# Placement of the two query–bias dot products on the vector engine during the first batch of the attention phase

A Trainium2 kernel in raw Bass, reviewed for correctness before it was run.

## The reference

~~~python
import numpy as np
import jax
import jax.numpy as jnp
def _softmax(x, axis=-1):
    return jax.nn.softmax(x, axis=axis)
def _gelu(x):
    return jax.nn.gelu(x, approximate=True)
def _silu(x):
    return jax.nn.silu(x)
def _sigmoid(x):
    return jax.nn.sigmoid(x)
def _layernorm(x, axis=-1, eps=1e-05):
    m = jnp.mean(x, axis=axis, keepdims=True)
    v = jnp.var(x, axis=axis, keepdims=True)
    return (x - m) / jnp.sqrt(v + eps)
def _scatter_add(tgt, idx, src, axis=0):
    return tgt.at[idx].add(src)
def _segment_sum(src, seg, n):
    return jax.ops.segment_sum(src, seg, n)
kernel_name = 'mk_xattn_ffn_d1_seqx_r4_dfd509'
def setup_inputs(seed: int=0):
    np.random.seed(seed)
    _w = jnp.asarray
    def _rec_inputs():
        import jax
        import jax.numpy as jnp
        _rk = jax.random.key(seed)
        x = -7.109e-05 + 0.9999 * jax.random.normal(jax.random.fold_in(_rk, 1), (8, 256, 1024), jnp.float32)
        _lenS = 256 - jax.random.randint(jax.random.fold_in(_rk, 7), (8,), 0, max(1, 256 // 4) + 1, jnp.int32)
        _lenS2 = 256 - jax.random.randint(jax.random.fold_in(_rk, 8), (8,), 0, max(1, 256 // 4) + 1, jnp.int32)
        _ctx_4096P = jax.random.normal(jax.random.fold_in(_rk, 11), (8, 16, 1024), jnp.float32)
        _ctx_4096c = jax.random.dirichlet(jax.random.fold_in(_rk, 511), 0.3 * jnp.ones((16,), jnp.float32), (8, 256))
        _ctx_4096t = jnp.einsum('bsk,bkd->bsd', _ctx_4096c, _ctx_4096P)
        _ctx_4096t = _ctx_4096t * jax.lax.rsqrt(jnp.mean(jnp.square(_ctx_4096t)) + 1e-12) * 0.953939
        ctx_4096 = -2.6191e-05 + 0.999952 * (_ctx_4096t + 0.3 * jax.random.normal(jax.random.fold_in(_rk, 611), (8, 256, 1024), jnp.float32))
        return (x, ctx_4096)
    x, ctx_4096 = _rec_inputs()
    def _L0_xattn_setup():
        import jax, jax.numpy as jnp
        import numpy as np
        TEXT_DIM = 1024
        FEATURE_DIM = 1024
        def _xavier_uniform(key, shape):
            fan_in, fan_out = (shape[1], shape[0])
            limit = float(np.sqrt(6.0 / (fan_in + fan_out)))
            return jax.random.uniform(key, shape, jnp.float32, -limit, limit)
        key = jax.random.key(seed)
        k1, k2, k3, k4 = jax.random.split(key, 4)
        text = jax.random.normal(k1, (8, 512, TEXT_DIM), jnp.float32)
        features = jax.random.normal(k2, (8, 144, FEATURE_DIM), jnp.float32)
        Wq = _xavier_uniform(k3, (FEATURE_DIM, TEXT_DIM))
        bq = jnp.zeros((FEATURE_DIM,), jnp.float32)
        Wk = _xavier_uniform(k4, (FEATURE_DIM, FEATURE_DIM))
        bk = jnp.zeros((FEATURE_DIM,), jnp.float32)
        return {'text': text, 'features': features, 'Wq': Wq, 'bq': bq, 'Wk': Wk, 'bk': bk}
    _L0_xattn_all = _L0_xattn_setup()
    _L0_xattn_in = {k: v for k, v in _L0_xattn_all.items() if k in ('Wq', 'bq', 'Wk', 'bk')}
    del _L0_xattn_all
    def _L0_ffn_setup():
        import jax, jax.numpy as jnp
        import numpy as np
        BLOCK = 64
        NF4_CODE = jnp.array([-1.0, -0.6961928009986877, -0.5250730514526367, -0.39491748809814453, -0.28444138169288635, -0.18477343022823334, -0.09105003625154495, 0.0, 0.07958029955625534, 0.16093020141124725, 0.24611230194568634, 0.33791524171829224, 0.44070982933044434, 0.5626170039176941, 0.7229568362236023, 1.0], dtype=jnp.float32)
        def dequant_nf4(q, absmax, shape):
            w = NF4_CODE[q.reshape(-1)]
            w = w.reshape(-1, BLOCK) * absmax[:, None]
            return w.reshape(shape)
        key = jax.random.key(seed)
        ks = jax.random.split(key, 7)
        HD, M = (1024, 3584)
        nblk = HD * M // BLOCK
        x = jax.random.normal(ks[0], (2, 512, HD), dtype=jnp.float32)
        gate_q = jax.random.randint(ks[1], (M, HD), 0, 16, dtype=jnp.int32)
        up_q = jax.random.randint(ks[2], (M, HD), 0, 16, dtype=jnp.int32)
        down_q = jax.random.randint(ks[3], (HD, M), 0, 16, dtype=jnp.int32)
        gate_absmax = jax.random.uniform(ks[4], (nblk,), dtype=jnp.float32) * 0.05
        up_absmax = jax.random.uniform(ks[5], (nblk,), dtype=jnp.float32) * 0.05
        down_absmax = jax.random.uniform(ks[6], (nblk,), dtype=jnp.float32) * 0.05
        return {'x': x, 'gate_q': gate_q, 'gate_absmax': gate_absmax, 'up_q': up_q, 'up_absmax': up_absmax, 'down_q': down_q, 'down_absmax': down_absmax}
    _L0_ffn_all = _L0_ffn_setup()
    _L0_ffn_in = {k: v for k, v in _L0_ffn_all.items() if k in ('gate_q', 'gate_absmax', 'up_q', 'up_absmax', 'down_q', 'down_absmax')}
    del _L0_ffn_all
    return {'x': x, 'ctx_4096': ctx_4096, 'L0_xattn_Wq': _L0_xattn_in['Wq'], 'L0_xattn_bq': _L0_xattn_in['bq'], 'L0_xattn_Wk': _L0_xattn_in['Wk'], 'L0_xattn_bk': _L0_xattn_in['bk'], 'L0_ffn_gate_q': _L0_ffn_in['gate_q'], 'L0_ffn_gate_absmax': _L0_ffn_in['gate_absmax'], 'L0_ffn_up_q': _L0_ffn_in['up_q'], 'L0_ffn_up_absmax': _L0_ffn_in['up_absmax'], 'L0_ffn_down_q': _L0_ffn_in['down_q'], 'L0_ffn_down_absmax': _L0_ffn_in['down_absmax']}
def reference(x, ctx_4096, L0_xattn_Wq, L0_xattn_bq, L0_xattn_Wk, L0_xattn_bk, L0_ffn_gate_q, L0_ffn_gate_absmax, L0_ffn_up_q, L0_ffn_up_absmax, L0_ffn_down_q, L0_ffn_down_absmax):
    import jax
    import jax.numpy as jnp
    def _L0_xattn_ref(text, features, Wq, bq, Wk, bk):
        import jax, jax.numpy as jnp
        import numpy as np
        TEXT_DIM = 1024
        FEATURE_DIM = 1024
        def _xavier_uniform(key, shape):
            fan_in, fan_out = (shape[1], shape[0])
            limit = float(np.sqrt(6.0 / (fan_in + fan_out)))
            return jax.random.uniform(key, shape, jnp.float32, -limit, limit)
        Q = jnp.einsum('btx,dx->btd', text, Wq) + bq
        K = jnp.einsum('bpx,dx->bpd', features, Wk) + bk
        scale = 1.0 / jnp.sqrt(jnp.asarray(K.shape[-1], K.dtype))
        scores = jnp.einsum('btd,bpd->btp', Q, K) * scale
        attn = jax.nn.softmax(scores, axis=-1)
        attended = jnp.einsum('btp,bpd->btd', attn, features)
        return attended
    def _L0_ffn_ref(x, gate_q, gate_absmax, up_q, up_absmax, down_q, down_absmax):
        import jax, jax.numpy as jnp
        import numpy as np
        BLOCK = 64
        NF4_CODE = jnp.array([-1.0, -0.6961928009986877, -0.5250730514526367, -0.39491748809814453, -0.28444138169288635, -0.18477343022823334, -0.09105003625154495, 0.0, 0.07958029955625534, 0.16093020141124725, 0.24611230194568634, 0.33791524171829224, 0.44070982933044434, 0.5626170039176941, 0.7229568362236023, 1.0], dtype=jnp.float32)
        def dequant_nf4(q, absmax, shape):
            w = NF4_CODE[q.reshape(-1)]
            w = w.reshape(-1, BLOCK) * absmax[:, None]
            return w.reshape(shape)
        HD = x.shape[-1]
        M = gate_q.shape[0]
        Wg = dequant_nf4(gate_q, gate_absmax, (M, HD))
        Wu = dequant_nf4(up_q, up_absmax, (M, HD))
        Wd = dequant_nf4(down_q, down_absmax, (HD, M))
        g = jnp.einsum('bsh,mh->bsm', x, Wg)
        u = jnp.einsum('bsh,mh->bsm', x, Wu)
        h = jax.nn.silu(g) * u
        return jnp.einsum('bsm,hm->bsh', h, Wd)
    x = x + _L0_xattn_ref(_layernorm(x, axis=-1), ctx_4096, L0_xattn_Wq, L0_xattn_bq, L0_xattn_Wk, L0_xattn_bk)
    x = x + _L0_ffn_ref(_layernorm(x, axis=-1), L0_ffn_gate_q, L0_ffn_gate_absmax, L0_ffn_up_q, L0_ffn_up_absmax, L0_ffn_down_q, L0_ffn_down_absmax)
    return x
_drawn_inputs = setup_inputs
def setup_inputs(seed=0):
    import zlib
    import numpy as np
    out = dict(_drawn_inputs(seed))
    spreads = {'L0_xattn_bq': (0.0, 0.423), 'L0_xattn_bk': (0.0, 0.8)}
    factors = {}
    for name, (base, spread) in spreads.items():
        noise = np.random.default_rng([zlib.crc32(name.encode()), seed]).standard_normal(out[name].shape)
        drawn = base * np.exp(spread * noise) if base else spread * noise
        out[name] = jnp.asarray(drawn.astype(out[name].dtype))
    for name, factor in factors.items():
        out[name] = (out[name] * factor).astype(out[name].dtype)
    return out
~~~

## The kernel before

This version passed the check below.

Parts that the change does not touch are left out, as marked.

~~~python
from contextlib import ExitStack
import numpy as np
import concourse.bass as bass
from concourse import mybir
ALU = mybir.AluOpType
ACT = mybir.ActivationFunctionType
AX = mybir.AxisListType
F32 = mybir.dt.float32
F16 = mybir.dt.float16
I32 = mybir.dt.int32
P = 128
BANK = 512
BATCH, SEQ, DIM = 8, 256, 1024
HID = 3584
QBLOCK = 64
TOK = BATCH * SEQ
KT = DIM // P
NT = TOK // P
TB = SEQ // P
CH = HID // P
KB = DIM // QBLOCK
MB = HID // QBLOCK
EPS = 1e-5
SCORE_SCALE = float(DIM) ** -0.5
X_SCALE = 1024.0
W_SCALE = 1024.0
H_BOUND_SCALE = 2.0 ** -5
A_BOUND = 2.0 ** 15
R_BOUND = 2.0 ** 15
K_BOUND = 2.0 ** 14
P_SCALE = 1024.0
TINY = 1e-15
RSQRT_SEED = 0x5F3759DF
NEWTON_STEPS = 3
ZERO_CODE = 7.0
FACTORS = [
# ... lines 37 to 44 left out
NF = len(FACTORS)
OPS = NF + 1
GU_EVENT = {0: (0, 0), 1: (0, 1), 2: (0, 2), 3: (0, 3), 8: (1, 0), 9: (1, 1), 10: (1, 2), 11: (1, 3)}
FIRST_GU_EVENT = {0: (0, 0), 1: (0, 1), 2: (0, 2), 3: (0, 3), 4: (1, 0), 6: (1, 1), 8: (1, 2), 10: (1, 3)}
DOWN_EVENT = {4: 0, 5: 1, 6: 2, 7: 3}
EVENTS = 12
PERIODS = CH // 2
FIRST_UNITS = 4
UNITS = 6 * CH
LEAD = 2
NBLK = TOK // BANK
Q_RING, P_RING = 3, 3
ROW_BANK, COL_BANK = 4, 3
EARLY_UNITS = 3
# ... lines 59 to 78 left out
PARTS = ((0, 0), (0, 1), (1, 0))
# ... lines 80 to 91 left out
class Units:
    def __init__(self, nc, stack):
        def sb(name, shape, dt):
            return stack.enter_context(nc.sbuf_tensor(name, shape, dt))
        def sem(name):
            return stack.enter_context(nc.semaphore(name))
# ... lines 98 to 163 left out
def xattn_ffn_kernel(nc, x, ctx, Wq, bq, Wk, bk, gate_q, gate_absmax, up_q, up_absmax, down_q, down_absmax, out):
    with ExitStack() as whole:
        def sb(name, shape, dt):
            return whole.enter_context(nc.sbuf_tensor(name, shape, dt))
# ... lines 168 to 187 left out
        t.ps = whole.enter_context(nc.psum_tensor("ps", [P, 8, BANK], F32))
        un = Units(nc, whole)
        with ExitStack() as attn:
            def sba(name, shape, dt):
                return attn.enter_context(nc.sbuf_tensor(name, shape, dt))
# ... lines 193 to 203 left out
def prepare(nc, t, un):
    with ExitStack() as st:
        def sb(name, shape, dt):
            return st.enter_context(nc.sbuf_tensor(name, shape, dt))
        def sem(name):
            return st.enter_context(nc.semaphore(name))
        ps, y = t.ps, t.y
        HALVES = DIM // BANK
        XQ = 4
# ... lines 213 to 231 left out
        s_acc, s_ahi, s_alo, s_top, s_topall, s_ain, s_self = (
            sem(n) for n in ("s_acc", "s_ahi", "s_alo", "s_top", "s_topall", "s_ain", "s_self"))
        first = [(n, 0, (n // 2, n % 2)) for n in range(EARLY_UNITS)]
        with nc.Block() as block:
            @block.sync
# ... lines 237 to 247 left out
            def _(act):
# ... lines 249 to 253 left out
                act.dma_start(bqk[:, 1, :], t.bk.rearrange("(k p) -> p k", p=P),
                              allow_slow_non_contiguous=True).then_inc(s_b, 16)
                for n, chunk, kind in first:
                    load_unit(nc, act, un, t, n, n % Q_RING, chunk, kind)
                for n, chunk, kind in first:
                    look_up(nc, act, un, n, n % P_RING, n % Q_RING, 16 * (n // Q_RING + 1), n % 2 == 0, range(OPS))
                act.wait_ge(s_ain, 1)
# ... lines 261 to 266 left out
            def _(pool):
# ... lines 268 to 274 left out
                pool.wait_ge(s_scales, 1)
                for n, chunk, kind in first:
                    scale_unit(nc, pool, un, t, n, n % P_RING, chunk, kind)
                pool.wait_ge(s_top, 2)
# ... lines 279 to 299 left out
            def _(dve):
# ... lines 301 to 324 left out
                nc.vector.tensor_scalar(top[:, 1:2], top[:, 1:2], TINY, None, ALU.max).then_inc(s_top, 1)
                for n, _, _ in first:
                    for _ in factors(nc, dve, un, n, n % P_RING, n % 2 == 0):
                        pass
# ... lines 329 to 375 left out
def attend(nc, t, un):
    with ExitStack() as st:
        def sb(name, shape, dt):
            return st.enter_context(nc.sbuf_tensor(name, shape, dt))
        def sem(name):
            return st.enter_context(nc.semaphore(name + "_a"))
# ... lines 382 to 389 left out
        R_RING = 4
        R32 = sb("R32", [P, R_RING, SEQ], F32)
        RT = sb("RT", [P, 2, KT, SEQ], F16)
# ... lines 393 to 405 left out
        s_xn, s_dot, s_t, s_xhi, s_xlo, s_kev, s_r, s_rev, s_scores, s_neg, s_probs = (
            sem(n) for n in ("s_xn", "s_dot", "s_t", "s_xhi", "s_xlo", "s_kev", "s_r", "s_rev", "s_scores", "s_neg", "s_probs"))
        s_pt, s_ptev, s_att, s_y, s_bn, s_stats, s_ln, s_bias, s_self = (
            sem(n) for n in ("s_pt", "s_ptev", "s_att", "s_y", "s_bn", "s_stats", "s_ln", "s_bias", "s_self"))
        HALVES = DIM // BANK
        XG = TB * HALVES
        ATT = TB * HALVES
        SCALE_AT = range(2, 2 + 2 * TB)
        PROBS_AT = 1
        KEYS_AT = range(4, 4 + XG)
        Y_GROUPS = HALVES * NT // NBLK
        Y_BETWEEN = 2
        X_FINISH = (1, 3)
        X_AT = (4, 2)
        UNIT_BANK = 6
# ... lines 421 to 426 left out
        LATER = {0: later[:2], BATCH - 1: later[2:]}
        FACTORS_AT = {0: (NF, 1, 2, 2), BATCH - 1: (3, 1, 1, 1)}
# ... lines 429 to 440 left out
        with nc.Block() as block:
# ... lines 442 to 458 left out
            def _(pool):
# ... lines 460 to 463 left out
                def step(b, parity):
                    first = isinstance(b, int) and b == 0
                    for o in range(KT):
                        pool.wait_ge(s_rev, KT * b + o + 1)
# ... lines 468 to 483 left out
            def _(pe):
# ... lines 485 to 529 left out
                def step(b, parity):
                    first = isinstance(b, int) and b == 0
                    last_one = isinstance(b, int) and b == BATCH - 1
                    if last_one:
# ... lines 534 to 536 left out
                    for o in range(KT):
                        wait(pe, s_rev, KT * b + o - 1)
                        if first and o == 1:
                            pe.wait_ge(s_bias, 1)
                        for k in range(KT):
                            for j, (a, c) in enumerate(PARTS):
                                last = nc.tensor.matmul(ps[:, 2 + o % 2, 0:SEQ], t.A[:, a, k, o * P:(o + 1) * P], xnT[:, c, k, :],
                                                        start=k == 0 and j == 0, stop=k == KT - 1 and j == len(PARTS) - 1)
                        last.then_inc(s_r, 1)
                        if o == PROBS_AT and not first:
                            turn_probs(b - 1)
                        if o == PROBS_AT and first:
                            for u in range(2, EARLY_UNITS):
                                turn_early(u)
                        if o in KEYS_AT:
                            turn_keys(b, o - KEYS_AT[0])
                    if first:
                        for g in range(len(X_FINISH)):
                            turn_x(b + 1, g)
# ... lines 556 to 582 left out
                finish(BATCH - 1, 1)
            @block.scalar
            def _(act):
                def x_hi(b, g):
                    act.wait_ge(s_t, 2 * XG * b + g + 1)
                    if isinstance(b, int) and b == BATCH and g == 0:
                        act.wait_ge(s_klo, TB * BATCH)
                    nc.scalar.copy(x_group(b, g)[1][0], ps[:, g % 2, :].rearrange("p (k t) -> p k t", k=4)).then_inc(s_xhi, 1)
                def step(b, parity):
                    first = isinstance(b, int) and b == 0
                    last_one = isinstance(b, int) and b == BATCH - 1
                    for o in range(KT):
                        act.wait_ge(s_r, KT * b + o + 1)
                        wait(act, s_rlo, KT * b + o - R_RING + 1)
                        nc.scalar.activation(R32[:, o % R_RING, :], ps[:, 2 + o % 2, 0:SEQ], ACT.Identity, scale=t.a_out[:, 0:1],
                                             bias=t.query_col[:, o:o + 1])
                        nc.scalar.activation(RT[:, 0, o, :], ps[:, 2 + o % 2, 0:SEQ], ACT.Identity, scale=t.a_out[:, 0:1],
                                             bias=t.query_col[:, o:o + 1]).then_inc(s_rev, 1)
                        if o in SCALE_AT:
                            i, hi = (o - SCALE_AT[0]) // 2, (o - SCALE_AT[0]) % 2 == 0
                            if hi:
                                act.wait_ge(s_kin, b + 1)
                                nc.scalar.activation(keys16[:, parity, 0, i, :], keys[:, i, :], ACT.Copy, scale=k_in[:, 0:1])
                            else:
                                nc.scalar.activation(keys[:, i, :], keys[:, i, :], ACT.Copy, scale=k_in[:, 0:1]).then_inc(s_khi, 1)
                        if o == PROBS_AT and not first:
                            turned_probs(b - 1)
                        if o == PROBS_AT and first:
                            for u in range(2, EARLY_UNITS):
                                keep_hi(nc, act, un, t, u, unit_dest(u)[0], unit_bank(u))
                        if o in KEYS_AT:
                            g = o - KEYS_AT[0]
                            i, h = g // HALVES, g % HALVES
                            act.wait_ge(s_t, 2 * XG * b + XG + g + 1)
                            nc.scalar.copy(keysT[:, 0, 4 * h:4 * h + 4, i * P:(i + 1) * P],
                                           ps[:, g % 2, :].rearrange("p (k t) -> p k t", k=4)).then_inc(s_kev, 1)
                        units = LATER.get(b, ()) if isinstance(b, int) else ()
                        for n in range(o * len(units), (o + 1) * len(units)):
                            u = units[n // OPS][0]
                            look_up(nc, act, un, u, u % P_RING, u % Q_RING, 16 * (u // Q_RING + 1), u % 2 == 0, (n % OPS,))
                        if last_one and o == 0:
                            keep_hi(nc, act, un, t, EARLY_UNITS, unit_dest(EARLY_UNITS)[0], unit_bank(EARLY_UNITS))
                    for g in range(len(X_FINISH)):
                        x_hi(b + 1, g)
                    for i in range(TB):
                        x_hi(b + 1, len(X_FINISH) + i)
                        act.wait_ge(s_neg, TB * b + i + 1)
                        nc.scalar.activation(probs[:, i, :], ps[:, 4 + i, 0:SEQ], ACT.Exp, bias=neg[:, i:i + 1],
                                             scale=exp_out[:, parity:parity + 1], accum_out=sums[:, i:i + 1]).then_inc(s_probs, 1)
                def turned_probs(b):
                    act.wait_ge(s_pt, b + 1)
                    nc.scalar.activation(probsT[:, 0, :, :].rearrange("p k t -> p (k t)"), ps[:, 4, :], ACT.Copy,
                                         scale=P_SCALE).then_inc(s_ptev, 1)
                for g in range(XG):
                    x_hi(0, g)
                    if g < 2:
                        keep_hi(nc, act, un, t, g, unit_dest(g)[0], unit_bank(g))
                act.wait_ge(s_bias, 1)
                batches(nc.scalar.Fori, step)
                x_hi(BATCH, XG)
                turned_probs(BATCH - 1)
                for g in range(XG + 1, Y_GROUPS):
                    x_hi(BATCH, g)
            @block.vector
            def _(dve):
                LINKS = 6 * TB + 2
                seen = [0]
                def link(b, op):
                    seen[0] += 1
                    op.then_inc(s_self, 1)
                    dve.wait_ge(s_self, LINKS * b + seen[0])
                ln_links = [0]
                def link_ln(op):
                    ln_links[0] += 1
                    op.then_inc(s_ln, 1)
                    dve.wait_ge(s_ln, ln_links[0])
                def normalise(b):
                    for i in range(TB):
                        if not isinstance(b, int) or b >= 1:
                            dve.wait_ge(s_t, 2 * XG * (b - 1) + HALVES * (i + 1))
                        nt = TB * b + i
                        nc.vector.tensor_scalar(xn[:, i, :], y[:, bass.ds(nt, 1), :].rearrange("p o d -> p (o d)"),
                                                t.mv[:, bass.ds(nt, 1), 0], t.rstd[:, bass.ds(nt, 1)],
                                                ALU.subtract, ALU.mult).then_inc(s_xn, 1)
                def bias_dots(b, parity):
                    for i in range(TB):
                        dve.wait_ge(s_xn, TB * b + i + 1)
                        wait(dve, s_dot, TB * b + i)
                        nc.vector.tensor_tensor_reduce(out=dump[:, :], in0=xn[:, i, :], in1=t.key_row[:, :], scale=1.0, scalar=0.0,
                                                       op0=ALU.mult, op1=ALU.add,
                                                       accum_out=dots[:, parity, i:i + 1]).then_inc(s_dot, 1)
                def x_lo(b, g):
                    hi, lo = x_group(b, g)[1]
                    dve.wait_ge(s_xhi, XG * b + g + 1)
                    nc.vector.tensor_tensor(lo, ps[:, g % 2, :].rearrange("p (k t) -> p k t", k=4), hi,
                                            ALU.subtract).then_inc(s_xlo, 1)
                def normalise_y(i):
                    if i >= 2:
                        dve.wait_ge(s_t, 2 * XG * BATCH + HALVES * (i - 1))
                    nc.vector.tensor_scalar(yn[:, i % 2, :], y[:, i, :], t.mv[:, i, 0:1], t.rstd[:, i:i + 1],
                                            ALU.subtract, ALU.mult).then_inc(s_xn, 1)
                def key_max(b):
                    dve.wait_ge(s_keys, 16 * (b + 1))
                    nc.vector.tensor_reduce(kmax[:, :], keys[:, :, :], axis=AX.XY, op=ALU.max,
                                            apply_absolute_value=True).then_inc(s_kmax, 1)
                def key_scales(b, parity):
                    seen[0] = 0
                    col = slice(parity, parity + 1)
                    dve.wait_ge(s_kall, b + 1)
                    link(b, nc.vector.tensor_scalar(kall[:, :], kall[:, :], TINY, None, ALU.max))
                    link(b, nc.vector.reciprocal(rk[:, :], kall[:, :]))
                    nc.vector.tensor_scalar(k_in[:, :], rk[:, :], K_BOUND, None, ALU.mult).then_inc(s_kin, 1)
                    nc.vector.tensor_scalar(score_out[:, col], kall[:, :], t.r_out[:, :], 1.0 / K_BOUND, ALU.mult, ALU.mult)
                    nc.vector.tensor_scalar(exp_out[:, col], kall[:, :], t.r_out[:, :], SCORE_SCALE / K_BOUND, ALU.mult, ALU.mult)
                    nc.vector.tensor_scalar(att_out[:, col], kall[:, :], 1.0 / (K_BOUND * P_SCALE), None, ALU.mult).then_inc(s_out, 1)
                def keys_lo(b, g):
                    i, h = g // HALVES, g % HALVES
                    dve.wait_ge(s_kev, XG * b + g + 1)
                    if g == XG - 1:
                        dve.wait_ge(s_klo, TB * (b + 1))
                    nc.vector.tensor_tensor(keysT[:, 1, 4 * h:4 * h + 4, i * P:(i + 1) * P],
                                            ps[:, g % 2, :].rearrange("p (k t) -> p k t", k=4),
                                            keysT[:, 0, 4 * h:4 * h + 4, i * P:(i + 1) * P], ALU.subtract).then_inc(s_ktlo, 1)
                def probs_lo(b):
                    dve.wait_ge(s_ptev, b + 1)
                    nc.vector.scalar_tensor_tensor(out=probsT[:, 1, :, :].rearrange("p k t -> p (k t)"), in0=ps[:, 4, :], scalar=P_SCALE,
                                                   in1=probsT[:, 0, :, :].rearrange("p k t -> p (k t)"),
                                                   op0=ALU.mult, op1=ALU.subtract).then_inc(s_ptlo, 1)
                def softmax(b, parity):
                    dve.wait_ge(s_dot, TB * (b + 1))
                    dve.wait_ge(s_out, b + 1)
                    wait(dve, s_y, ATT * b)
                    for i in range(TB):
                        x_lo(b + 1, len(X_FINISH) + i)
                        dve.wait_ge(s_scores, TB * b + i + 1)
                        link(b, nc.vector.reduce_max(mx[:, i:i + 1], ps[:, 4 + i, 0:SEQ], AX.X))
                        link(b, nc.vector.scalar_tensor_tensor(out=row[:, i:i + 1], in0=dots[:, parity, i:i + 1], scalar=1.0 / X_SCALE,
                                                               in1=t.bias_dot[:, :], op0=ALU.mult, op1=ALU.add))
                        link(b, nc.vector.scalar_tensor_tensor(out=top[:, i:i + 1], in0=mx[:, i:i + 1], scalar=score_out[:, parity:parity + 1],
                                                               in1=row[:, i:i + 1], op0=ALU.mult, op1=ALU.add))
                        link(b, nc.vector.tensor_tensor(top[:, i:i + 1], row[:, i:i + 1], top[:, i:i + 1], ALU.subtract))
                        nc.vector.tensor_scalar(neg[:, i:i + 1], top[:, i:i + 1], SCORE_SCALE, None, ALU.mult).then_inc(s_neg, 1)
                    for i in range(TB):
                        dve.wait_ge(s_probs, TB * b + i + 1)
                        link(b, nc.vector.reciprocal(rsum[:, parity, i:i + 1], sums[:, i:i + 1]))
                        link(b, nc.vector.tensor_scalar(rsum[:, parity, i:i + 1], rsum[:, parity, i:i + 1],
                                                        att_out[:, parity:parity + 1], None, ALU.mult))
                def residual(b, parity):
                    for i in range(TB):
                        for h in range(HALVES):
                            n = i * HALVES + h
                            tile = y[:, bass.ds(TB * b + i, 1), h * BANK:(h + 1) * BANK].rearrange("p o d -> p (o d)")
                            dve.wait_ge(s_att, ATT * b + n + 1)
                            nc.vector.scalar_tensor_tensor(out=tile, in0=ps[:, 6 + n % 2, :], scalar=rsum[:, parity, i:i + 1],
                                                           in1=tile, op0=ALU.mult, op1=ALU.add).then_inc(s_y, 1)
                            if n in X_FINISH:
                                x_lo(b + 2, X_FINISH.index(n))
                def scales_of_most():
                    dve.wait_ge(s_stats, BATCH - 2)
                    most = slice(0, TB * (BATCH - 2))
                    for i in range(TB * (BATCH - 2)):
                        last = nc.vector.bn_aggr(t.mv[:, i, :], t.all_stats[:, i, :, :].rearrange("p a b -> p (a b)"))
                    link_ln(last)
                    for _ in rsqrt(nc, t.rstd[:, most], t.mv[:, most, 1], t.guess[:, most], t.var[:, most], link_ln):
                        pass
                def statistics(b):
                    for i in range(TB):
                        for h in range(HALVES):
                            tile = y[:, bass.ds(TB * b + i, 1), h * BANK:(h + 1) * BANK].rearrange("p o d -> p (o d)")
                            last = nc.vector.bn_stats(stats[:, i, h, :], tile)
                    last.then_inc(s_bn, 1)
                    dve.wait_ge(s_bn, b + 1)
                    nc.vector.tensor_copy(t.all_stats[:, bass.ds(TB * b, TB), :, :], stats[:, :, :, :]).then_inc(s_stats, 1)
                def step(b, parity):
                    first = isinstance(b, int) and b == 0
                    last_one = isinstance(b, int) and b == BATCH - 1
                    key_scales(b, parity)
                    if first:
                        for u in range(2, EARLY_UNITS):
                            keep_lo(nc, dve, un, t, u, *unit_dest(u), unit_bank(u))
                    else:
                        probs_lo(b - 1)
                    if last_one:
                        keep_lo(nc, dve, un, t, EARLY_UNITS, *unit_dest(EARLY_UNITS), unit_bank(EARLY_UNITS))
                        scales_of_most()
                        normalise_y(0)
                        normalise_y(1)
                    else:
                        normalise(b + 1)
                        if not first:
                            bias_dots(b + 1, 1 - parity)
                    units = LATER.get(b, ()) if isinstance(b, int) else ()
                    todo = (0 for u, _, _ in units for _ in factors(nc, dve, un, u, u % P_RING, u % 2 == 0))
                    for g in range(XG):
                        if units:
                            for _, _ in zip(range(FACTORS_AT[b][g]), todo):
                                pass
                        keys_lo(b, g)
                    for _ in todo:
                        pass
                    if first:
                        for g in range(len(X_FINISH)):
                            x_lo(b + 1, g)
                    else:
                        residual(b - 1, 1 - parity)
                    if first:
                        dve.wait_ge(s_bias, 1)
                        bias_dots(0, 0)
                        bias_dots(1, 1)
                    if last_one:
                        normalise_y(2)
                    softmax(b, parity)
                    if not last_one:
                        key_max(b + 1)
                    if not first and not last_one:
                        statistics(b - 1)
                normalise(0)
                for g in range(XG):
                    x_lo(0, g)
                key_max(0)
                nc.vector.tensor_scalar(t.query_col[:, :], ps[:, COL_BANK, 0:KT], t.r_in[:, :], None, ALU.mult)
                nc.vector.tensor_copy(t.bias_dot[:, :], ps[:, COL_BANK, KT:KT + 1])
                nc.vector.tensor_copy(t.key_row[:, :].rearrange("p (h n) -> p h n", h=HALVES),
                                      ps[:, ROW_BANK:ROW_BANK + HALVES, :]).then_inc(s_bias, 1)
                for u in range(2):
                    keep_lo(nc, dve, un, t, u, *unit_dest(u), unit_bank(u))
                batches(nc.vector.Fori, step)
                x_lo(BATCH, XG)
                probs_lo(BATCH - 1)
                normalise_y(3)
                x_lo(BATCH, XG + 1)
                halves = iter([(i, half) for i in range(NT - 2 * TB, NT - TB) for half in range(HALVES)])
                def some_statistics(count):
                    for _, (i, half) in zip(range(count), halves):
                        nc.vector.bn_stats(t.all_stats[:, i, half, :], y[:, i, half * BANK:(half + 1) * BANK])
                some_statistics(2)
                for n in range(ATT):
                    i, h = n // HALVES, n % HALVES
                    cols = slice(h * BANK, (h + 1) * BANK)
                    dve.wait_ge(s_att, ATT * (BATCH - 1) + n + 1)
                    nc.vector.scalar_tensor_tensor(out=y[:, NT - TB + i, cols], in0=ps[:, 6 + n % 2, :], scalar=rsum[:, 1, i:i + 1],
                                                   in1=y[:, NT - TB + i, cols], op0=ALU.mult, op1=ALU.add).then_inc(s_y, 1)
                    if XG + Y_BETWEEN + n < Y_GROUPS:
                        x_lo(BATCH, XG + Y_BETWEEN + n)
                    if 0 < n < ATT - 1:
                        some_statistics(1)
def feed_forward(nc, t, un):
    with ExitStack() as st:
        def sb(name, shape, dt):
            return st.enter_context(nc.sbuf_tensor(name, shape, dt))
        def sem(name):
            return st.enter_context(nc.semaphore(name + "_f"))
        y, ps = t.y, t.ps
        wd = sb("wd", [P, 3, 2, DIM], F16)
        h = sb("h", [P, 3, 2, TOK], F16)
        act_buf = sb("act_buf", [P, 2, BANK], F32)
        gate_now = sb("gate_now", [P, 2], F32)
        xn = h[:, 2, :, :].rearrange("p a b -> p (a b)").bitcast(F32).rearrange("p (i d) -> p i d", i=2)
        names = ("s_xn", "s_xt", "s_xhi", "s_xlo", "s_g", "s_u", "s_silu", "s_h", "s_hhi", "s_hlo", "s_down", "s_y", "s_out", "s_gate",
                 "s_self")
        s_xn, s_xt, s_xhi, s_xlo, s_g, s_u, s_silu, s_h, s_hhi, s_hlo, s_down, s_y, s_out, s_gate, s_self = (
            sem(n) for n in names)
        HALVES = DIM // BANK
        OUT = NT * HALVES
        STORES = (4, 4, 4, 2, 1, 1)
        LATE_STEPS = 2
        XG = HALVES * NT // NBLK
        def weights_of(chunk_odd, down_parity, kind):
            mat, half = kind
            if mat < 2:
                return gate_up_dest(un, chunk_odd, mat, half)
            return [wd[:, slot_of(chunk_odd, down_parity), part, half * BANK:(half + 1) * BANK] for part in range(2)]
        def dest(p_parity, e):
            if e < 4:
                return weights_of(1, 0, (e // 2, e % 2))
            if e < 6:
                return weights_of(0, p_parity, (2, e - 4))
            if e < 10:
                return weights_of(0, 0, ((e - 6) // 2, e % 2))
            return weights_of(1, 0, (2, e - 10))
        def ahead(p, e, lead=LEAD):
            return (p, e + lead) if e + lead < EVENTS else (p + 1, e + lead - EVENTS)
        def exists(p, e):
            if isinstance(p, int) and p >= PERIODS:
                return False
            return has_unit(p, e)
        def count(p, e):
            u = FIRST_UNITS + EVENTS * p + e
            return u - 4 if isinstance(p, int) and p == PERIODS - 1 and e >= 10 else u
        def periods(eng_loop, period):
            period(0, 0)
            with eng_loop(0, (PERIODS - 2) // 2) as j:
                period(2 * j + 1, 1)
                period(2 * j + 2, 0)
            period(PERIODS - 1, (PERIODS - 1) % 2)
        def slot_number(u, e):
            return u if isinstance(u, int) else FIRST_UNITS + e
        def x_part(n, part):
            i, half = n // HALVES, n % HALVES
            i, n = i % (BANK // P), i // (BANK // P)
            return t.xT[:, n, part, 4 * half:4 * half + 4, i * P:(i + 1) * P]
        def next_x(p, e):
            return range((e + 1) * XG, (e + 2) * XG) if isinstance(p, int) and p == 0 and e < NBLK - 1 else ()
        with nc.Block() as block:
            @block.sync
            def _(sp):
                def load(u, ring, pair, chunk, kind):
                    if kind != (2, 0):
                        sp.wait_ge(un.s_act, OPS * (u + pair - Q_RING + 1))
                    load_unit(nc, sp, un, t, u, ring, chunk, kind)
                def period(p, parity):
                    for e in range(EVENTS):
                        if exists(p, e) and (e >= LEAD or not (isinstance(p, int) and p == 0)):
                            _, chunk, kind = unit_of(p, e)
                            u = count(p, e)
                            if not exists(p, e - 1) and kind == (2, 0):
                                sp.wait_ge(un.s_act, OPS * (u - Q_RING + 1))
                            load(u, slot_number(u, e) % Q_RING, e in (3, 9), chunk, kind)
                periods(nc.sync.Fori, period)
                start = 0
                for tiles in STORES:
                    sp.wait_ge(s_y, OUT * (PERIODS - 1) + (start + tiles) * HALVES)
                    sp.dma_start(t.out_t[:, start:start + tiles, :], y[:, start:start + tiles, :]).then_inc(s_out, 16)
                    start += tiles
                sp.wait_ge(s_out, 16 * len(STORES))
            @block.gpsimd
            def _(pool):
                def scale(p, e):
                    if exists(p, e):
                        _, chunk, kind = unit_of(p, e)
                        u = count(p, e)
                        scale_unit(nc, pool, un, t, u, slot_number(u, e) % P_RING, chunk, kind)
                def hidden_lo(p, parity, e):
                    odd, n = block_of(p, e)
                    b = NBLK * (2 * p + odd) + n
                    pool.wait_ge(s_hhi, b + 1)
                    cols = slice(n * BANK, (n + 1) * BANK)
                    s = slot_of(odd, parity)
                    nc.gpsimd.tensor_tensor(h[:, s, 1, cols], act_buf[:, n % 2, :], h[:, s, 0, cols], ALU.subtract).then_inc(s_hlo, 1)
                def period(p, parity):
                    for e in range(EVENTS):
                        scale(*ahead(p, e, LEAD + 1))
                        if block_of(p, e):
                            hidden_lo(p, parity, e)
                scale(0, LEAD)
                periods(nc.gpsimd.Fori, period)
            @block.scalar
            def _(act):
                def x_hi(n):
                    act.wait_ge(s_xt, n - XG + 1)
                    nc.scalar.copy(x_part(n, 0), ps[:, 6 + n % 2, :].rearrange("p (k t) -> p k t", k=4)).then_inc(s_xhi, 1)
                def unit_args(p, e):
                    u = count(p, e)
                    k = slot_number(u, e)
                    q_count = 16 * (k // Q_RING + 1)
                    if not isinstance(u, int):
                        q_count = q_count + 16 * (EVENTS // Q_RING) * p
                    return u, k % P_RING, k % Q_RING, q_count, e % 2 == 0
                def weights_hi(p, parity, e):
                    keep_hi(nc, act, un, t, count(p, e), dest(parity, e)[0], e % 2)
                def silu(p, e):
                    odd, n = block_of(p, e)
                    b = NBLK * (2 * p + odd) + n
                    act.wait_ge(s_g, b + 1)
                    wait(act, s_hlo, b - 1)
                    if e == 0:
                        act.wait_ge(s_gate, p + 1)
                    nc.scalar.activation(act_buf[:, n % 2, :], ps[:, 2 + n % 2, :], ACT.Silu,
                                         scale=gate_now[:, odd:odd + 1]).then_inc(s_silu, 1)
                def hidden_hi(p, parity, e):
                    odd, n = block_of(p, e)
                    act.wait_ge(s_h, NBLK * (2 * p + odd) + n + 1)
                    nc.scalar.copy(h[:, slot_of(odd, parity), 0, n * BANK:(n + 1) * BANK], act_buf[:, n % 2, :]).then_inc(s_hhi, 1)
                def period(p, parity):
                    for e in range(EVENTS):
                        p2, e2 = ahead(p, e)
                        args = unit_args(p2, e2) if exists(p2, e2) else None
                        groups = next_x(p, e)
                        if exists(p, e):
                            weights_hi(p, parity, e)
                        for i in range(OPS):
                            if i == OPS // 2 and block_of(p, e):
                                silu(p, e)
                            if args and i > 0:
                                look_up(nc, act, un, *args, (i,))
                            if groups:
                                x_hi(groups[i])
                        if exists(*ahead(p, e, LEAD + 1)):
                            look_up(nc, act, un, *unit_args(*ahead(p, e, LEAD + 1)), (0,))
                        if block_of(p, e):
                            hidden_hi(p, parity, e)
                look_up(nc, act, un, *unit_args(0, LEAD), (0,))
                periods(nc.scalar.Fori, period)
# ... lines 976 to 1114 left out
_INS = ["x", "ctx_4096", "L0_xattn_Wq", "L0_xattn_bq", "L0_xattn_Wk", "L0_xattn_bk", "L0_ffn_gate_q",
        "L0_ffn_gate_absmax", "L0_ffn_up_q", "L0_ffn_up_absmax", "L0_ffn_down_q", "L0_ffn_down_absmax"]
def kernel(**inputs):
# ... lines 1118 to 1121 left out
    for name in _INS:
        a = np.ascontiguousarray(inputs[name])
        arrays[f"in_{name}"] = a
        args.append(nc.dram_tensor(f"in_{name}", a.shape, mybir.dt.from_np(a.dtype), kind="ExternalInput").ap())
    args.append(nc.dram_tensor("out_0", (BATCH, SEQ, DIM), F32, kind="ExternalOutput").ap())
# ... lines 1127 to 1130 left out
~~~

## The change

The attention step computes, per token, a dot product of the normalised input with `key_row`, which softmax uses in its row term. In the first step the products for batches 0 and 1 were issued together, late. The change issues the batch 0 product before `normalise(b + 1)` refills `xn`, so it reads batch 0's own rows. The batch 1 product moves behind `softmax(b, parity)`, off the path to the first probabilities.

~~~diff
--- before.py
+++ after.py
@@ -759,8 +759,10 @@
                     key_scales(b, parity)
                     if first:
                         for u in range(2, EARLY_UNITS):
                             keep_lo(nc, dve, un, t, u, *unit_dest(u), unit_bank(u))
+                        dve.wait_ge(s_bias, 1)
+                        bias_dots(0, 0)
                     else:
                         probs_lo(b - 1)
                     if last_one:
                         keep_lo(nc, dve, un, t, EARLY_UNITS, *unit_dest(EARLY_UNITS), unit_bank(EARLY_UNITS))
@@ -784,15 +786,13 @@
                         for g in range(len(X_FINISH)):
                             x_lo(b + 1, g)
                     else:
                         residual(b - 1, 1 - parity)
-                    if first:
-                        dve.wait_ge(s_bias, 1)
-                        bias_dots(0, 0)
-                        bias_dots(1, 1)
                     if last_one:
                         normalise_y(2)
                     softmax(b, parity)
+                    if first:
+                        bias_dots(1, 1)
                     if not last_one:
                         key_max(b + 1)
                     if not first and not last_one:
                         statistics(b - 1)
~~~

## The check

The check is the build for the chip, then a run in the instruction-level simulator with its race detector on. The run must end, and the outputs must be finite and agree with the reference within bounds. The ways it can end:

A. it passes
B. a data race: two accesses to the same memory (SBUF, PSUM or DRAM) that nothing orders, a PSUM bank conflict among them
C. a semaphore race: a wait that different increments can meet, or an increment or clear that is not ordered with a wait and can change what the wait sees
D. deadlock or hang: instructions wait on each other for ever, whether the build finds the cycle, the simulator stops, or the run times out
E. NaN or inf turns up in an output or on the way
F. wrong values: finite, but they differ from the reference by more than the check allows
G. a read of memory that was never written or still holds another tile's data, or an access out of bounds
H. the build refuses the kernel: no space, an operand or instruction that the hardware rules do not allow, or a check of the builder such as low-precision accumulation
I. the chip stops the program with an error

## The review, before the run

Only vector-engine instructions move, and only in step 0. `bias_dots` touches `xn`, `key_row`, `dump`, `dots`, `s_xn` and `s_dot`; `s_bias` is waited on in front of it.

**`xn`, contents.** It is indexed by `i` alone, so it holds one batch. `normalise(0)` fills it before the loop, and step 0 refills it through `normalise(b + 1)`. The old order read it for batch 0 after the refill, so `dots[:, 0, :]` held batch 1's products. The new order reads batch 0's rows. `bias_dots(1, 1)` reads batch 1's rows, which stay until `normalise(2)` in step 1.

**Why the old order passed.** `row` enters as `top = mx*score_out + row`, then `top = row - top`. It cancels up to rounding, and the term is constant along the softmax axis. Correcting it cannot move the output beyond rounding.

**`xn`, write after read.** `bias_dots(0, 0)` at i=1 waits for `s_dot` 1, so the i=0 read is finished before `normalise(1)` starts. The i=1 read is followed by `normalise(1)` writing `xn[:, 1, :]`, with no semaphore on that read. Both are on the vector queue, the read is issued first, and the engine takes instructions in order.

The passing version has the same pattern on ScalarE. `keys16[...]` is copied from `keys[:, i, :]`, and one `o` later `keys[:, i, :]` is overwritten in place. The `s_r` and `s_rlo` waits between do not depend on that copy. The detector therefore accepts a same-engine write after read.

For `bias_dots(1, 1)` against `normalise(2)`, the two links of `key_scales(1)` stand between. PE's reads of `xn` are still guarded by the `s_t` wait in `normalise` (2 and 4 for batch 1).

**`s_xn`.** `normalise(0)` makes it 2, and `bias_dots(0, 0)` waits for 1 and 2. `normalise(1)` makes it 4, and `bias_dots(1, 1)` waits for 3 and 4. All these increments are earlier on the same queue, so nothing can block.

**`s_dot`.** It is 2 after batch 0. `softmax(0)` waits for `TB * (b + 1)` = 2, now met exactly. `bias_dots(1, 1)` waits for 2 and 3 and leaves 4. In step 1, `bias_dots(2, 0)` waits for 4 and 5, and `softmax(1)` waits for 4. Totals and order of increments are unchanged. These waits also order the `dump` rewrites.

**`dots`.** Column 0 is written before `softmax(0)` reads it, and column 1 before `softmax(1)`. `bias_dots(2, 0)` rewrites column 0 in step 1, after the linked reads of `softmax(0)`. No read is uninitialised.

**`s_bias`, `key_row`.** The increment is on the vector engine's own copy before the loop, and `dve.wait_ge(s_bias, 1)` moved with the first call. `t.bias_dot`, used in softmax, remains behind that wait.

**`s_self`.** `LINKS = 6 * TB + 2` = 14: two links in `key_scales`, eight and four in `softmax`. `bias_dots` uses no link, so the count holds.

**Deadlock.** Neither moved call waits on another engine. `normalise(1)`, `keys_lo`, `x_lo` and softmax keep their mutual order, so PE and ScalarE meet the same sequence, slightly later. `key_max(1)` is delayed by two reductions; its consumer waits on `s_kmax`.

**PSUM and operand rules.** The moved instruction has SBUF inputs and touches no bank in the visible code. Operands and shapes are unchanged.

**Least trusted place.** The allocation of `dump` is not shown, and this kernel does alias buffers: `x_hi` waits for `s_klo` before its first write for `BATCH`. If `dump` were a view of `probs`, `bias_dots(1, 1)` after `softmax(0)` would destroy probabilities not yet transposed. Steady-state steps write `dump` after `probs_lo(b - 1)`, so they would not expose it. Nothing visible suggests such a view; a private scratch is the natural reading.

Chances: A 0.92, B 0.03, C 0.01, D 0.01, E 0.005, F 0.015, G 0.005, H 0.003, I 0.002.

Forecast: A.

## The result

The version failed with a data race.

~~~text
RaceCondition: Single-core race (core 0)
WRITE(xT) without proper synchronization with prior op READ(xT) which is DVE instruction #187, but this WRITE is only synchronized with DVE instructions through #186.
Prior Instruction I-2858 : DVE TENSOR_TENSOR_REDUCE wait:S[s_dot_a]>=1 out=[dt.float32@dump_set:[[1024, 128], [1, 1024]], dt.float32@dots_set+1:[[4, 128], [1, 1]]] in=[dt.float32@xT_set+3072:[[16384, 128], [1, 1024]], dt.float32@key_row_set:[[1024, 128], [1, 1024]], 0, 1] isa_opcode=174 verify=True op_name=TENSOR_TENSOR_REDUCE rd1_en=True subdim=0 shape=CustomDveShape.TTSS imm2=0.0 row=1 perf_max=0 stateful=False 
Current Instruction I-2862 : DVE TensorScalarPtr wait:S[s_t_a]>=4 out=[dt.float32@xT_set+3072:[[16384, 128], [1, 1024]]] in=[dt.float32@y_set+3072:[[16384, 128], [1, 1024]], dt.float32@mv_set+6:[[32, 128], [2, 1]], dt.float32@rstd_set+3:[[16, 128], [1, 1]]] op0=AluOpType.subtract reverse0=False op1=AluOpType.mult reverse1=False apply_transpose=False is_tensor_scalar_addr=False is_scalar_tensor_tensor=False is_tensor_tensor_scan=False negate_second_output=False  update:S[s_xn_a]++1
~~~

## The repair

A later version passed the same check. Against the failing version:

~~~diff
--- before.py
+++ after.py
@@ -654,18 +654,19 @@
                 ln_links = [0]
                 def link_ln(op):
                     ln_links[0] += 1
                     op.then_inc(s_ln, 1)
                     dve.wait_ge(s_ln, ln_links[0])
                 def normalise(b):
                     for i in range(TB):
                         if not isinstance(b, int) or b >= 1:
                             dve.wait_ge(s_t, 2 * XG * (b - 1) + HALVES * (i + 1))
+                            dve.wait_ge(s_dot, TB * b)
                         nt = TB * b + i
                         nc.vector.tensor_scalar(xn[:, i, :], y[:, bass.ds(nt, 1), :].rearrange("p o d -> p (o d)"),
                                                 t.mv[:, bass.ds(nt, 1), 0], t.rstd[:, bass.ds(nt, 1)],
                                                 ALU.subtract, ALU.mult).then_inc(s_xn, 1)
                 def bias_dots(b, parity):
                     for i in range(TB):
                         dve.wait_ge(s_xn, TB * b + i + 1)
                         wait(dve, s_dot, TB * b + i)
                         nc.vector.tensor_tensor_reduce(out=dump[:, :], in0=xn[:, i, :], in1=t.key_row[:, :], scale=1.0, scalar=0.0,
~~~

## Why

The colliding pair is in step 0 of the vector block, where `b` is 0 and `first` is true. The change puts `bias_dots(0, 0)` directly before `normalise(b + 1)`, which there is `normalise(1)`.

**Which instructions they are**
- I-2858 waits `S[s_dot_a]>=1` and writes `dots_set+1`. In `bias_dots(0, 0)`, `wait(dve, s_dot, TB * b + i)` gives 1 for i = 1, and `dots[:, 0, 1:2]` is element 1. It is therefore the second dot product, and it reads `xn[:, 1, :]`.
- I-2862 waits `S[s_t_a]>=4` and reads `y_set+3072`, `mv_set+6` and `rstd_set+3`. That is nt = 3, so b = 1 and i = 1, and the wait is `2 * XG * 0 + HALVES * 2` = 4. It writes `xn[:, 1, :]`.
- Both name `xT_set+3072`. The buffer `xn` is evidently a view of the memory of `xT`.

**Why nothing orders them**
- The dot for i = 1 increments `s_dot` to 2, but no wait for 2 stands before the write.
- The last wait that reports new vector progress is the one for `s_dot` 1, which covers the dot for i = 0. The dot for i = 1 is the next vector instruction in code order. This fits the message: the read is #187, and the write is ordered only through #186.
- The only waits between are those of `normalise`, for `s_t` 2 and 4. Before the loop, `x_lo(0, g)` waits for `s_xhi` 4, which follows ScalarE's wait for `s_t` 4. The count 4 was thus reached before the dot was issued and says nothing about it.
- The first wait for `s_dot` 2 is `dve.wait_ge(s_dot, TB * (b + 1))` in `softmax`. In step 0 it comes after `normalise(1)`.

**Why the earlier version passed**
There, each `bias_dots` read was followed by the links of a softmax and of `key_scales` before the next `normalise` wrote `xn`. A link waits on a later vector instruction. The word "through" in the message suggests that such a wait covers every earlier vector instruction too.

The moved `bias_dots(1, 1)` still has the two links of the next `key_scales` before `normalise(2)`. It is not part of the report.

**The repair**
It is one line, `dve.wait_ge(s_dot, TB * b)` in `normalise`. For b = 1 it waits for 2, so both dots of batch 0 have completed before either slot of `xn` is rewritten. This is a real order on the unordered pair and does not merely quiet the check.

At i = 0 the wait is stricter than slot 0 needs, because the wait for 1 already covered that read. For b of 2 and more it waits for the dots up to batch b - 1, which the links already ordered, so it is redundant there. It cannot block, since the increments stand earlier on the same queue. The diff has no unrelated line, and the moved calls stay where the change put them.

**Not settled**
ScalarE copies `keys[:, i, :]` into `keys16` and later overwrites `keys[:, i, :]` in place, with no order between them visible. That passed. Why the detector accepts that pair and refuses this one is not shown.

## On a chip

Harm on a chip from this pair looks unlikely but is not shown. By the code, the `normalise(1)` write of slot 0 runs between the read and the write, and the Trainium skill's VectorE page reports that one intervening vector instruction removed the stale reads it measured. Those measurements are of read after write, and the page also says that a vector instruction that is not held may start before earlier ones finish, so write after read stays open.

## The review in hindsight

The review found the exact pair: "The i=1 read is followed by `normalise(1)` writing `xn[:, 1, :]`, with no semaphore on that read." It then closed the suspicion with "The detector therefore accepts a same-engine write after read."

That step carried one ScalarE case, an overwrite in place, over to this pair on VectorE without a check. It put B at 0.03 and named `dump` as the least trusted place.

The vector block itself argued against that step. `bias_dots` waits on its own engine's semaphore, `wait(dve, s_dot, TB * b + i)`, before it rewrites `dump`. `softmax` puts its dependent steps behind `link`. In the old order, links stood between every `bias_dots` read of `xn` and the next overwrite. Asking which wait first observes `s_dot` = 2 leads to `softmax`, after the write.

The counts of `s_dot`, `s_xn` and `s_self`, and the note that the links of `key_scales(1)` stand before `normalise(2)`, were right.

## What to carry to other kernels

When an instruction is moved on one engine, list what it reads and find the next write to those bytes, then name the wait between them that observes the moved instruction's completion. Program order on VectorE did not satisfy the race detector here, not even with another vector instruction between. A move can lose an order that unrelated waits had been giving by chance. A pattern that passed in one place does not license a similar one elsewhere.
